# A change to a kernel

A Trainium2 kernel in Tile for eight cores. Each change is traced through the code before it is run; then its result is given, and at the end why.

## The inputs

From the reference program:

~~~python
kernel_name = 'mk_perceiver_d1_seqx_r2_19bc0a'
~~~

The reference program's inputs, by name, type and shape, before any split over the cores:

~~~text
x: bfloat16 [8, 64, 512]
ctx_1024: bfloat16 [8, 1601, 512]
L0_xattn_Wq: bfloat16 [512, 512]
L0_xattn_bq: bfloat16 [512]
L0_xattn_Wk: bfloat16 [512, 512]
L0_xattn_bk: bfloat16 [512]
L0_xattn_Wv: bfloat16 [512, 512]
L0_xattn_bv: bfloat16 [512]
L0_xattn_Wo: bfloat16 [512, 512]
L0_xattn_bo: bfloat16 [512]
L0_attn_W_qkv: bfloat16 [512, 1536]
L0_attn_b_qkv: bfloat16 [1536]
L0_attn_W_out: bfloat16 [512, 512]
L0_attn_b_out: bfloat16 [512]
L0_ffn_w_gate: bfloat16 [1408, 512]
L0_ffn_w_up: bfloat16 [1408, 512]
L0_ffn_w_down: bfloat16 [512, 1408]
~~~

## The kernel

This version passes the check below.

~~~python
import math
import ml_dtypes
import numpy as np
from concourse import bass, mybir
from concourse.libnrt import PhysicalAddress, get_dma_mask_from_physical, logical_to_physical_core_id
BF = mybir.dt.bfloat16
F32 = mybir.dt.float32
F16 = mybir.dt.float16
I16 = mybir.dt.int16
ACT = mybir.ActivationFunctionType
ALU = mybir.AluOpType
AXX = mybir.AxisListType.X
GROUPS = [list(range(8))]
ET = mybir.EngineType
AX = ("core_a", "core_b", "hbm")
D, T, H, I = 512, 64, 16, 1408
IS = I // 8
HALF_I = I // 2
GN = (96, 80)
HBLK = ((128, 128, 128), (128, 128, 64))
EPS = 1e-5
FLOOR = 1e-12
SC = 2.0**14
MAGIC = 1.5 * 2.0**23 * 512.0
BIG = 3.0e38
def input_shard_spec():
    return {
        "x": (AX, None, None),
        "ctx_1024": (AX, None, None),
        "L0_ffn_w_gate": (AX, None),
        "L0_ffn_w_up": (AX, None),
        "L0_ffn_w_down": (AX, None),
    }
def _dft():
    t = np.arange(T)
    r = np.arange(T)
    k = np.where(r <= 32, r, r - 32)
    ang = 2 * np.pi * np.outer(t, k) / T
    cosr = (r <= 32)[None, :]
    f1 = np.where(cosr, np.cos(ang), np.sin(ang)) / T
    f2 = np.where(cosr, np.sin(ang), np.cos(ang)) / T
    f2[:, [0, 32]] = 0.0
    w = np.where((k == 0) | (k == 32), 1.0, 2.0)[:, None]
    cosm = w * np.cos(ang.T) / T
    sinm = w * np.sin(ang.T) / T
    sgn = np.where(r <= 32, 1.0, -1.0)[:, None]
    sinm[[0, 32]] = 0.0
    a = np.concatenate([cosm, -sgn * sinm], 0) / (D // H) * T * T
    b = np.concatenate([cosm, sgn * sinm], 0) * T
    return f1, f2, a, b
def kernel(tc, ins, outs):
    nc = tc.nc
    out = outs[0]
    bf = ml_dtypes.bfloat16
    f1, f2, a_m, b_m = _dft()
    f_np = np.concatenate([f1, f1, f2], 1).astype(np.float16)
    pair = (np.arange(128)[:, None] % 64 == np.arange(128)[None, :] % 64).astype(np.float32)
    half_np = np.zeros((128, 2), np.float32)
    half_np[:64, 0] = 1.0
    half_np[64:, 1] = 1.0
    c32_np = np.concatenate([pair / D, a_m, half_np, T * np.eye(128)[:, :16]], 1).astype(np.float32)
    f_d = nc.inline_tensor(f_np, name="c_f")
    c32_d = nc.inline_tensor(c32_np, name="c_32")
    id_d = nc.inline_tensor(np.eye(128).astype(bf), name="c_id")
    b_d = nc.inline_tensor(b_m.astype(np.float16), name="c_b")
    def wview(ap):
        return ap.rearrange("(c p) n -> p c n", p=128)
    with (
        tc.sbuf_pool(name="sb", bufs=1) as sb,
        tc.psum_pool(name="pb", bufs=3) as pb,
        tc.psum_pool(name="pt", bufs=1) as ptp,
        tc.psum_pool(name="pw", bufs=1) as pwp,
        tc.psum_pool(name="psm", bufs=1) as psm,
        tc.psum_pool(name="pdm", bufs=1) as pdm,
    ):
        _n = [0]
        def S(shape, dt, name):
            return sb.tile(shape, dt, name=name)
        def PB(shape=(128, 512), dt=F32):
            _n[0] += 1
            return pb.tile(list(shape), dt, name=f"pb{_n[0]}", tag="pb")
        sm_bank = [psm.tile([128, 512], F32, name=f"sm{b}") for b in range(2)]
        dm_bank = pdm.tile([128, 512], F32, name="dm_bank")
        _c = [0, 0]
        def PS(p, n, b):
            o = _c[b]
            _c[b] += n
            return sm_bank[b][0:p, o:o + n]
        gath = S([128, 2, 4, 256], BF, "gath")
        wall = [S([128, 8, 8 * GN[gi]], BF, f"wall{gi}") for gi in range(2)]
        wsend = [S([128, 4, 2 * GN[gi]], BF, f"wsend{gi}") for gi in range(2)]
        wdall = S([128, 8, 6 * 128], BF, "wdall")
        wdsend = S([128, 6, 128], BF, "wdsend")
        raw = S([128, 3, 512], BF, "raw")
        rawd = S([128, HALF_I], BF, "rawd")
        eps_t = S([128, 1], F32, "eps_t")
        epf_t = S([128, 1], F32, "epf_t")
        onec = S([128, 1], BF, "onec")
        mx = S([H, 8], F32, "mx")
        scr = S([128, 512], BF, "scr")
        bx = S([128, 5, D], BF, "bx")
        bqkv = S([128, 3 * D], BF, "bqkv")
        row = S([128, 320], BF, "row")
        sdrow = S([128, T], F16, "sdrow")
        warm_t = S([128, D], BF, "warm_t")
        x_t = S([T, D], BF, "x_t")
        ctx_t = S([T, D], BF, "ctx_t")
        f_t = S([T, 192], F16, "f_t")
        c32 = S([128, 128 + 64 + 2 + 16], F32, "c32")
        ident_t = S([128, 128], BF, "ident")
        b_t = S([128, T], F16, "b_t")
        wk_t = S([128, 4, D], BF, "wk_t")
        wq_t = S([128, 4, D], BF, "wq_t")
        wv_t = S([128, 4, D], BF, "wv_t")
        wo_t = S([128, 4, D], BF, "wo_t")
        wqkv_t = S([128, 4, 3 * D], BF, "wqkv_t")
        wout_t = S([128, 4, D], BF, "wout_t")
        bout_b = S([128, 256], BF, "bout_b")
        pairD = c32[:, 0:128]
        a_t = c32[:, 128:192]
        hsel = c32[:, 192:194]
        eye16 = c32[0:16, 194:210]
        ident = ident_t[:]
        e1, e2, ones1 = row[:, 0:128], row[:, 128:256], row[:, 256:320]
        def warm(k, n=512):
            for _ in range(k):
                nc.tensor.matmul(dm_bank[:, 0:n], warm_t[:, 0:128], warm_t[:, 0:n], start=True, stop=True)
        with (
            tc.collective(replica_groups=GROUPS, shared_outs=[gath[:], wall[0][:], wall[1][:], wdall[:]], sems=5) as cc,
            tc.manual_schedule(engines={ET.PE, ET.Activation, ET.DVE, ET.Pool}),
        ):
            sem_gu = cc.sems[0:2]
            sem_d, sem_o = cc.sems[2], cc.sems[3:5]
            g, u, d = ins["L0_ffn_w_gate"], ins["L0_ffn_w_up"], ins["L0_ffn_w_down"]
            nc.sync.dma_start(out=x_t[:], in_=ins["x"][0])
            nc.scalar.dma_start(out=ctx_t[:], in_=ins["ctx_1024"][0, 0:T])
            nc.sync.dma_start(out=wk_t[:], in_=wview(ins["L0_xattn_Wk"][:]))
            wq_v = wview(ins["L0_xattn_Wq"][:])
            nc.sync.dma_start(out=wq_t[:, :, 0:256], in_=wq_v[:, :, 0:256])
            nc.sync.dma_start(out=wq_t[:, :, 256:512], in_=wq_v[:, :, 256:512])
            nc.sync.dma_start(out=c32[:], in_=c32_d[:])
            nc.sync.dma_start(out=raw[0:96, 0, :], in_=g[0:96, :])
            nc.sync.dma_start(out=raw[96:128, 0, :], in_=u[0:32, :])
            nc.sync.dma_start(out=wv_t[:], in_=wview(ins["L0_xattn_Wv"][:]))
            nc.sync.dma_start(out=raw[0:64, 1, :], in_=u[32:96, :])
            nc.sync.dma_start(out=raw[64:128, 1, :], in_=g[96:160, :])
            nc.sync.dma_start(out=wo_t[:], in_=wview(ins["L0_xattn_Wo"][:]))
            nc.sync.dma_start(out=raw[0:16, 2, :], in_=g[160:176, :])
            nc.sync.dma_start(out=raw[16:96, 2, :], in_=u[96:176, :])
            wqkv_v = wview(ins["L0_attn_W_qkv"][:])
            for k in (1, 2, 0):
                nc.sync.dma_start(out=wqkv_t[:, :, k * D:(k + 1) * D], in_=wqkv_v[:, :, k * D:(k + 1) * D])
            for h in range(2):
                nc.sync.dma_start(out=rawd[h * 64:(h + 1) * 64, :], in_=d[:, h * HALF_I:(h + 1) * HALF_I])
            nc.sync.dma_start(out=wout_t[:], in_=wview(ins["L0_attn_W_out"][:]))
            nc.vector.memset(eps_t[:], EPS)
            nc.vector.memset(bx[:, 0:2, :], 0.0)
            nc.vector.memset(warm_t[:], 0.0)
            nc.vector.memset(row[:], 0.0)
            nc.vector.memset(row[0:1, 0:1], 1.0)
            nc.vector.memset(row[0:1, 64:65], 1.0)
            nc.vector.memset(row[0:1, 128:129], 1.0)
            nc.vector.memset(row[0:1, 256:320], 1.0)
            nc.vector.memset(bx[:, 2:5, :], 0.0)
            nc.scalar.activation(scr[:, 0:1], eps_t[:], ACT.Sqrt)
            warm(5)
            nc.gpsimd.dma_start(out=f_t[:], in_=f_d[:])
            for i, nme in ((1, "bk"), (0, "bq"), (2, "bv"), (3, "bo")):
                nc.gpsimd.dma_start(out=bx[0:1, i, :], in_=ins["L0_xattn_" + nme][:].unsqueeze(0))
            nc.gpsimd.dma_start(out=bx[0:1, 4, :], in_=ins["L0_attn_b_out"][:].unsqueeze(0))
            nc.gpsimd.dma_start(out=b_t[:], in_=b_d[:])
            nc.gpsimd.dma_start(out=ident_t[:], in_=id_d[:])
            nc.gpsimd.memset(bqkv[:], 0.0)
            nc.gpsimd.dma_start(out=bqkv[0:1, :], in_=ins["L0_attn_b_qkv"][:].unsqueeze(0))
            nc.gpsimd.memset(wdsend[64:128, 5, :], 0.0)
            nc.gpsimd.memset(gath[:], 0.0)
            class Quant:
                def __init__(self, src, out_bf, nq, nb, tag, p=128, floor=FLOOR * SC, unit=1.0):
                    self.src, self.out, self.floor, self.p, self.unit = src, out_bf, floor, p, unit
                    self.am, self.sc, self.iv = [S([128, nq, nb], F32, v + tag)[0:p] for v in ("am", "sc", "iv")]
                    self.yt = S([128, nq, nb, 16], F16, "y" + tag)
                    self.y = self.yt[0:p]
                    self.shape = [p, nq, nb, 16]
                def bc(self, ap):
                    return ap.unsqueeze(3).to_broadcast(self.shape)
                def reduce(self, b=slice(None)):
                    nc.vector.tensor_reduce(self.am[:, :, b], self.src[:, :, b], AXX, ALU.max, apply_absolute_value=True)
                def f0(self):
                    nc.vector.tensor_scalar(self.sc, self.am, SC / 6.0 / self.unit, self.floor, ALU.mult, ALU.max)
                def f1(self):
                    nc.vector.reciprocal(self.iv, self.sc)
                def factors(self):
                    self.f0()
                    self.f1()
                def scale(self, eng, b=slice(None)):
                    y, src, iv = self.y[:, :, b], self.src[:, :, b], self.bc(self.iv)[:, :, b]
                    if self.unit == 1.0:
                        eng.tensor_tensor(y, src, iv, ALU.mult)
                    else:
                        eng.scalar_tensor_tensor(y, src, 1.0 / self.unit, iv, ALU.mult, ALU.mult)
                def round(self, exact_ties=False, cols=slice(None)):
                    yi = self.yt[0:self.p].rearrange("p q b k -> p (q b k)").bitcast(I16)[:, cols]
                    if exact_ties:
                        nc.vector.tensor_scalar(yi, yi, 255.0, None, ALU.add)
                        nc.vector.tensor_scalar(yi, yi, -512, None, ALU.bitwise_and)
                    else:
                        nc.vector.tensor_scalar(yi, yi, MAGIC, MAGIC, ALU.add, ALU.subtract)
                def rescale(self, eng, b=slice(None)):
                    eng.tensor_tensor(self.out[:, :, b], self.y[:, :, b], self.bc(self.sc)[:, :, b], ALU.mult)
            def v1(ap):
                return ap.rearrange("p (q b k) -> p q b k", q=1, k=16)
            rq_t = S([128, 3, 512], BF, "rq_t")
            WN = (128, 128, 96)
            W = [Quant(v1(raw[0:n, p, :]), v1(rq_t[0:n, p, :]), 1, 32, f"w{p}", p=n) for p, n in enumerate(WN)]
            rd_t = [S([128, 4 * GN[gi]], BF, f"rd{gi}") for gi in range(2)]
            rd_v = rawd[:].rearrange("p (q b k) -> p q b k", q=4, k=16)
            DQ = [
                Quant(rd_v[:, :, gi * 6:gi * 6 + GN[gi] // 16, :], rd_t[gi][:].rearrange("p (q b k) -> p q b k", q=4, k=16),
                      4, GN[gi] // 16, f"d{gi}")
                for gi in range(2)
            ]
            wps = {}
            def wtr(p):
                n = WN[p]
                ps = pwp.tile([128, 4, 128], BF, name=f"ptw{p}", tag="pw")
                for c in range(4):
                    nc.tensor.transpose(ps[:, c, 0:n], rq_t[0:n, p, c * 128:(c + 1) * 128], ident[0:n, 0:n])
                wps[p] = ps
            def wcopy(p, part=0):
                ps = wps[p]
                if p == 0:
                    nc.scalar.copy(wsend[0][:, :, 0:128], ps[:])
                elif p == 1 and part == 0:
                    nc.scalar.copy(wsend[0][:, :, 128:192], ps[:, :, 0:64])
                elif p == 1:
                    nc.scalar.copy(wsend[1][:, :, 0:64], ps[:, :, 64:128])
                else:
                    nc.scalar.copy(wsend[1][:, :, 64:160], ps[:, :, 0:96])
            def wcast(gi):
                inc = cc.remote_dma_broadcast_einops(
                    wall[gi][:], wsend[gi][:].rearrange("p c n -> p (c n)"), remote_sem=sem_gu[gi], repeat="R p f -> S p R f")
                return lambda: cc.wait_inc(sem_gu[gi], inc, acquire=[wall[gi][:]])
            def dtr(gi):
                ps = pwp.tile([128, 3, 128], BF, name=f"ptd{gi}", tag="pw")
                for b, n in enumerate(HBLK[gi]):
                    nc.tensor.transpose(ps[0:n, b, :], rd_t[gi][:, b * 128:b * 128 + n], ident)
                wps[3 + gi] = ps
            def dcopy(gi):
                ps = wps[3 + gi]
                if gi == 0:
                    nc.scalar.copy(wdsend[:, 0:3, :], ps[:])
                else:
                    nc.scalar.copy(wdsend[:, 3:5, :], ps[:, 0:2, :])
                    nc.scalar.copy(wdsend[0:64, 5, :], ps[0:64, 2, :])
            def pqf(ap):
                return ap.rearrange("k (p q f) -> k q p f", p=2, q=2)
            def half_mm(terms, ps=None, start=True, stop=True):
                ps = ps or PB((128, 256))
                for i, (lhs, w) in enumerate(terms):
                    for q in range(2):
                        nc.tensor.matmul(ps[q * 64:(q + 1) * 64, :].rearrange("t (p f) -> t p f", p=2), lhs, pqf(w)[:, q],
                                         start=start and i == 0, stop=stop and i == len(terms) - 1)
                return ps
            st = S([T, 6], F32, "st")
            mv = S([T, 2], F32, "mv")
            rs1 = S([T, 1], F32, "rs1")
            xn1 = S([T, D], F16, "xn1")
            nc.vector.bn_stats(out=st[:], in_=x_t[:])
            nc.vector.bn_aggr(out=mv[:], in_=st[:])
            nc.scalar.activation(rs1[:], mv[:, 1:2], ACT.Sqrt, bias=eps_t[0:T])
            nc.vector.reciprocal(rs1[:], rs1[:])
            nc.vector.tensor_scalar(xn1[:], x_t[:], mv[:, 0:1], rs1[:], ALU.subtract, ALU.mult)
            def dft(src, f, name, copy):
                ps = PB((128, 4, 128))
                for c in range(4):
                    nc.tensor.matmul(ps[:, c, :], src[:, c * 128:(c + 1) * 128], f, start=True, stop=True)
                r = S([128, 4, 128], F16, name)
                copy(r[:], ps[:])
                return r
            def proj(fT, w, e, bias, k0=0, n=D):
                ps = PB((128, n))
                ks = slice(k0, k0 + n)
                for c in range(4):
                    nc.tensor.matmul(ps[:], fT[:, c, :], w[:, c, ks], start=(c == 0), stop=False)
                nc.tensor.matmul(ps[:], e, bias[:, ks], start=False, stop=True)
                return ps
            nc.vector.memset(epf_t[:], EPS * (FLOOR * SC) ** 2)
            nc.vector.memset(onec[:], 1.0)
            nc.vector.memset(sdrow[:], 0.0)
            cF = dft(ctx_t, f_t[:, 64:192], "cF", nc.scalar.copy)
            warm(1)
            nc.scalar.activation(scr[0:T, 0:1], rs1[:], ACT.Exp, scale=0.0)
            xF = dft(xn1, f_t[:, 0:128], "xF", nc.vector.tensor_copy)
            kf_ps = [proj(cF, wk_t, e2, bx[:, 1, :], k * 256, 256) for k in range(2)]
            kf = S([128, D], F32, "kf")
            for k in range(2):
                nc.scalar.copy(kf[:, k * 256:(k + 1) * 256], kf_ps[k][:])
            qf_ps = [proj(xF, wq_t, e1, bx[:, 0, :], k * 256, 256) for k in range(2)]
            pr = S([128, D], F32, "pr")
            gm = S([128, H], F32, "gm")
            for k in range(2):
                ks = slice(k * 256, (k + 1) * 256)
                nc.vector.tensor_tensor(pr[:, ks], qf_ps[k][:], kf[:, ks], ALU.mult)
                nc.vector.tensor_reduce(gm[:, k * 8:(k + 1) * 8], pr[:, ks].rearrange("p (h d) -> p h d", d=32), AXX, ALU.add)
            warm(3)
            corr, corr_e = PS(H, T, 0), PS(H, T, 1)
            for o in (corr, corr_e):
                nc.tensor.matmul(o, gm[:], a_t, start=True, stop=True)
            W[0].reduce()
            bb_ps = PB((128, 256))
            half_mm([(ones1, bx[:, 4, :])], bb_ps)
            nc.scalar.copy(bout_b[:], bb_ps[:])
            x2_ps = ptp.tile([128, 256], F32, name="x2_ps", tag="pt")
            half_mm([(ident[0:T, 0:T], x_t[:]), (ones1, bx[:, 3, :])], x2_ps, stop=False)
            vf_ps = [proj(cF, wv_t, e2, bx[:, 2, :], k * 256, 256) for k in range(2)]
            vf = S([128, D], F16, "vf")
            nc.vector.max(mx[:], corr)
            nmx = S([H, 1], F32, "nmx")
            nc.vector.tensor_scalar(nmx[:], mx[:, 0:1], -1.0, None, ALU.mult)
            nc.vector.memset(mx[:, 4:8], BIG)
            mr = S([H, T], F32, "mr")
            nc.vector.match_replace(mr[:], mx[:], corr, BIG)
            W[0].f0()
            ex = S([H, T], F32, "ex")
            nc.scalar.activation(ex[:], corr_e, ACT.Exp, bias=nmx[:])
            for k in range(2):
                nc.scalar.copy(vf[:, k * 256:(k + 1) * 256], vf_ps[k][:])
            cw = S([H, T], F32, "cw")
            sm = S([H, 1], F32, "sm")
            nc.vector.scalar_tensor_tensor(cw[:], mr[:], BIG, ex[:], ALU.is_ge, ALU.mult, accum_out=sm[:])
            rsm = S([H, 1], F32, "rsm")
            nc.vector.reciprocal(rsm[:], sm[:])
            dg = S([H, H], F32, "dg")
            nc.vector.tensor_scalar(dg[:], eye16, rsm[:], None, ALU.mult)
            W[0].f1()
            W[0].scale(nc.gpsimd)
            cT_ps = PS(T, H, 1)
            nc.tensor.matmul(cT_ps, cw[:], dg[:], start=True, stop=True)
            cT = S([T, H], F16, "cT")
            nc.vector.tensor_copy(cT[:], cT_ps)
            warm(1)
            cf_ps = PS(128, H, 0)
            nc.tensor.matmul(cf_ps, f_t[:, 0:128], cT[:], start=True, stop=True)
            warm(2)
            yf = S([128, D], F16, "yf")
            oT = S([128, 4, T], F16, "oT")
            for k in range(2):
                ks = slice(k * 256, (k + 1) * 256)
                nc.vector.tensor_tensor(
                    yf[:, ks].rearrange("p (h d) -> p h d", d=32), vf[:, ks].rearrange("p (h d) -> p h d", d=32),
                    cf_ps[:, k * 8:(k + 1) * 8].unsqueeze(2).to_broadcast([128, 8, 32]), ALU.mult)
                oT_ps = PB((128, 2, T))
                for c in range(2):
                    kc = 2 * k + c
                    nc.tensor.matmul(oT_ps[:, c, :], yf[:, kc * 128:(kc + 1) * 128], b_t[:], start=True, stop=True)
                nc.scalar.copy(oT[:, 2 * k:2 * k + 2, :], oT_ps[:])
                if k == 0:
                    warm(1)
            nc.scalar.activation(scr[:, 1:2], oT[:, 3, 0:1], ACT.Sqrt, scale=0.0)
            W[0].round(True)
            W[0].rescale(nc.gpsimd)
            W[1].reduce()
            x2 = S([128, 256], F32, "x2")
            s2 = S([128, 2], F32, "s2")
            half_mm([(oT[:, c, :], wo_t[:, c, :]) for c in range(4)], x2_ps, start=False)
            wtr(0)
            wcopy(0)
            nc.vector.tensor_scalar(x2[:], x2_ps[:], 1.0, 0.0, ALU.mult, ALU.add, accum_out=s2[:, 0:1])
            W[1].factors()
            W[1].scale(nc.gpsimd)
            x2b = S([128, 256], F32, "x2b")
            nc.gpsimd.tensor_tensor(x2b[:], x2[:], bout_b[:], ALU.add)
            m2_ps = PS(128, 1, 1)
            nc.tensor.matmul(m2_ps, pairD, s2[:, 0:1], start=True, stop=True)
            xc = S([128, 256], BF, "xc")
            nc.vector.tensor_scalar(xc[:], x2[:], m2_ps, None, ALU.subtract)
            nc.scalar.activation(scr[:, 0:256], xc[:], ACT.Square, accum_out=s2[:, 1:2])
            W[2].reduce(slice(0, 16))
            def transpose2(src, name):
                ps = ptp.tile([128, 2, 128], BF, name="pt_" + name, tag="pt")
                for c in range(2):
                    nc.tensor.transpose(ps[:, c, :], src[:, c * 128:(c + 1) * 128], ident)
                r = S([128, 2, 128], BF, name)
                nc.vector.tensor_copy(r[:], ps[:])
                return lambda kc: r[:, kc // 2, (kc % 2) * 64:(kc % 2 + 1) * 64]
            xcT = transpose2(xc, "xcT")
            vr_ps = PS(128, 66, 0)
            nc.tensor.matmul(vr_ps[0:1, 0:64], s2[:, 1:2], pairD[:, 0:64], start=True, stop=True)
            nc.scalar.activation(sdrow[0:1, :], vr_ps[0:1, 0:64], ACT.Sqrt, bias=eps_t[0:1])
            def qkv_terms(k):
                cols = slice(k * D, (k + 1) * D)
                return [(xcT(c), wqkv_t[:, c, cols]) for c in range(4)] + [(sdrow[:], bqkv[:, cols])]
            k_ps = half_mm(qkv_terms(1))
            W[2].reduce(slice(16, 32))
            W[1].round(True)
            W[1].rescale(nc.gpsimd)
            W[2].factors()
            W[2].scale(nc.gpsimd)
            vt = qkv_terms(2)
            v_ps = half_mm(vt[:2], stop=False)
            nc.tensor.matmul(vr_ps[:, 64:65], pairD, s2[:, 1:2], start=True, stop=True)
            v512 = S([128, 1], F32, "v512")
            nc.vector.tensor_scalar(v512[:], vr_ps[:, 64:65], EPS, float(D), ALU.add, ALU.mult)
            DQ[0].reduce()
            ks = S([128, 1], F32, "ks")
            nc.scalar.activation(scr[:, 0:256], k_ps[:], ACT.Square, accum_out=ks[:])
            k_sb = S([128, 256], F32, "k_sb")
            nc.scalar.copy(k_sb[:], k_ps[:])
            half_mm(vt[2:], v_ps, start=False)
            kn_ps = PS(128, 1, 1)
            nc.tensor.matmul(kn_ps, pairD, ks[:], start=True, stop=True)
            lk = S([128, 1], F32, "lk")
            nc.scalar.activation(lk[:], kn_ps, ACT.Sqrt, scale=v512[:])
            kvp = S([128, 256], BF, "kvp")
            nc.vector.tensor_tensor(kvp[:], v_ps[:], k_sb[:], ALU.mult)
            nc.vector.reciprocal(lk[:], lk[:])
            rk = S([128, 2], BF, "rk")
            nc.vector.tensor_scalar(rk[:], hsel, lk[:], None, ALU.mult)
            DQ[0].factors()
            DQ[1].reduce()
            wtr(1)
            wcopy(1)
            wcopy(1, 1)
            qT_ps = [PB((128, 2, T)) for _ in range(2)]
            for j in range(4):
                js = slice(j * 128, (j + 1) * 128)
                for c in range(4):
                    nc.tensor.matmul(qT_ps[j // 2][:, j % 2, :], wqkv_t[:, c, js], xcT(c), start=(c == 0), stop=False)
                nc.tensor.matmul(qT_ps[j // 2][:, j % 2, :], bqkv[:, js], sdrow[:], start=False, stop=True)
            cast0 = wcast(0)
            DQ[0].scale(nc.gpsimd)
            kvT_ps = PS(128, 4, 0).rearrange("p (c h) -> p c h", c=2)
            for c in range(2):
                nc.tensor.matmul(kvT_ps[:, c, :], kvp[:, c * 128:(c + 1) * 128], rk[:], start=True, stop=True)
            qT = S([128, 4, T], BF, "qT")
            qsq = S([128, 4, T], BF, "qsq")
            oq = S([128, 4, T], BF, "oq")
            for c in range(2):
                cs = slice(2 * c, 2 * c + 2)
                nc.scalar.copy(qT[:, cs], qT_ps[c][:])
                nc.vector.tensor_tensor(
                    oq[:, cs], qT[:, cs], kvT_ps[:, c, :].unsqueeze(2).to_broadcast([128, 2, T]), ALU.mult)
            nc.scalar.activation(qsq[:], qT[:], ACT.Square)
            W[2].round(True)
            W[2].rescale(nc.gpsimd)
            DQ[1].factors()
            DQ[1].scale(nc.gpsimd)
            DQ[0].round(True)
            DQ[0].rescale(nc.gpsimd)
            y_ps = half_mm([(oq[:, c, :], wout_t[:, c, :]) for c in range(4)])
            qn_ps = PS(128, 1, 1)
            for c in range(4):
                for h in range(2):
                    nc.tensor.matmul(qn_ps[h * 64:(h + 1) * 64, :], qsq[:, c, :], onec[:], start=(c == 0), stop=(c == 3))
            rq = S([128, 1], F32, "rq")
            nc.scalar.activation(rq[:], qn_ps, ACT.Sqrt)
            nc.vector.reciprocal(rq[:], rq[:])
            wtr(2)
            wcopy(2)
            cast1 = wcast(1)
            x3 = S([128, 256], F32, "x3")
            s3 = S([128, 2], F32, "s3")
            nc.vector.scalar_tensor_tensor(x3[:], y_ps[:], rq[:], x2b[:], ALU.mult, ALU.add, accum_out=s3[:, 0:1])
            nc.scalar.activation(scr[:, 0:256], x3[:], ACT.Square, accum_out=s3[:, 1:2])
            KF = FLOOR * SC
            m3_ps, e3_ps = PS(128, 1, 0), PS(128, 1, 1)
            warm(1)
            nc.tensor.matmul(m3_ps, pairD, s3[:, 0:1], start=True, stop=True)
            nb3 = S([128, 1], F32, "nb3")
            nc.vector.scalar_tensor_tensor(nb3[:], m3_ps, m3_ps, eps_t[:], ALU.mult, ALU.subtract, reverse1=True)
            d3 = S([128, 256], F32, "d3")
            nc.vector.tensor_scalar(d3[:], x3[:], m3_ps, None, ALU.subtract)
            nc.tensor.matmul(e3_ps, pairD, s3[:, 1:2], start=True, stop=True)
            sd3 = S([128, 1], F32, "sd3")
            nc.scalar.activation(sd3[:], e3_ps, ACT.Sqrt, bias=nb3[:])
            dtr(0)
            dcopy(0)
            nc.scalar.activation(scr[:, 2:3], sd3[:], ACT.Silu, scale=0.0)
            xq = S([128, 256], BF, "xq")
            XQ = Quant(v1(d3[:]), v1(xq[:]), 1, 16, "x", floor=sd3[:], unit=KF)
            XQ.reduce()
            warm(3)
            XQ.factors()
            for k in range(2):
                XQ.scale(nc.vector, slice(k * 8, (k + 1) * 8))
            for k in range(2):
                XQ.round(cols=slice(k * 128, (k + 1) * 128))
            for k in range(2):
                XQ.rescale(nc.vector, slice(k * 8, (k + 1) * 8))
            r3 = S([128, 1], F32, "r3")
            nc.vector.reciprocal(r3[:], sd3[:])
            nc.vector.tensor_scalar(r3[:], r3[:], KF, None, ALU.mult)
            xqT = transpose2(xq, "xqT")
            DQ[1].round(True)
            DQ[1].rescale(nc.gpsimd)
            dtr(1)
            dcopy(1)
            inc_d = cc.remote_dma_broadcast_einops(
                wdall[:], wdsend[:].rearrange("p c n -> p (c n)"), remote_sem=sem_d, repeat="R p f -> S p R f")
            o_w = [w[:].rearrange("p r (c s n) -> p r c s n", c=4, s=2) for w in wall]
            hq = [S([128, 4 * GN[gi]], BF, f"hq{gi}") for gi in range(2)]
            hqT = [S([128, 3, 128], BF, f"hqT{gi}") for gi in range(2)]
            casts = [cast0, cast1]
            gus, HQ, hhs = [], [], []
            for gi in range(2):
                casts[gi]()
                n = GN[gi]
                gu = []
                for k in range(2):
                    ps = PB((128, 4 * n))
                    for c in range(4):
                        for h in range(2):
                            nc.tensor.matmul(ps[h * 64:(h + 1) * 64, :].rearrange("p (r n) -> p r n", r=4), xqT(c),
                                             o_w[gi][:, h * 4:h * 4 + 4, c, k, :], start=(c == 0), stop=(c == 3))
                    gu.append(ps)
                sg = S([128, 4 * n], F32, f"sg{gi}")
                nc.scalar.activation(sg[:], gu[0][:], ACT.Silu, scale=r3[:])
                hh = S([128, 4 * n], F32, f"hh{gi}")
                gus.append((gu[1], sg, hh))
                HQ.append(Quant(v1(hh[:]), v1(hq[gi][:]), 1, n // 4, f"h{gi}"))
            warm(5)
            def hmul(gi):
                up, sg, hh = gus[gi]
                nc.vector.scalar_tensor_tensor(hh[:], up[:], r3[:], sg[:], ALU.mult, ALU.mult)
            for gi in range(2):
                hmul(gi)
                HQ[gi].reduce()
                HQ[gi].factors()
                HQ[gi].scale(nc.vector)
                HQ[gi].round()
                HQ[gi].rescale(nc.vector)
            def htr(gi):
                ps = ptp.tile([128, 3, 128], BF, name=f"pth{gi}", tag="pt")
                pw = pwp.tile([128, 128], BF, name=f"ptg{gi}", tag="pw")
                m = HBLK[gi][2]
                for b in range(2):
                    nc.tensor.transpose(ps[:, b, :], hq[gi][:, b * 128:(b + 1) * 128], ident)
                nc.tensor.transpose(pw[0:m, :], hq[gi][:, 256:256 + m], ident)
                nc.scalar.copy(hqT[gi][:, 0:2, :], ps[:, 0:2, :])
                if gi == 0:
                    nc.scalar.copy(hqT[gi][:, 2, :], pw[:])
                else:
                    nc.vector.tensor_copy(hqT[gi][0:m, 2, :], pw[0:m, :])
            htr(0)
            htr(1)
            cc.wait_inc(sem_d, inc_d, acquire=[wdall[:]])
            wd5 = wdall[:].rearrange("p r (b h n) -> p r b h n", b=6, h=2)
            res = S([128, 2, 128], BF, "res")
            o_ps = [PB((128, 128)) for _ in range(2)]
            def down(gi, p):
                for b in range(3):
                    for hf in range(2):
                        n = HBLK[gi][b]
                        for q in range(2):
                            r0 = p * 4 + q * 2
                            nc.tensor.matmul(
                                o_ps[p][q * 64:(q + 1) * 64, :].rearrange("p (r n) -> p r n", r=2),
                                hqT[gi][0:n, b, hf * 64:(hf + 1) * 64], wd5[0:n, r0:r0 + 2, gi * 3 + b, hf, :],
                                start=(gi + b + hf == 0), stop=(gi == 1 and b == 2 and hf == 1))
            down(0, 0)
            down(0, 1)
            for p in range(2):
                down(1, p)
                nc.vector.tensor_tensor(res[:, p, :], o_ps[p][:], x3[:, p * 128:(p + 1) * 128], ALU.add)
            def phys(lg, arm):
                return PhysicalAddress.from_phys(logical_to_physical_core_id(lg, arm.node_id_4) % 128, node_id=arm.node_id_4)
            for arm in tc.SwitchCoreId([mybir.EngineType.Pool], n=128):
                lg = arm.logical
                me = lg % 8
                dpa = phys(lg - me, arm)
                mask = get_dma_mask_from_physical(arm.pa.phys, dpa.phys)
                for p in range(2):
                    for q in range(2):
                        cc.remote_dma(gath[(me % 2) * 64:(me % 2 + 1) * 64, p, me // 2, q * 128:(q + 1) * 128],
                                      res[q * 64:(q + 1) * 64, p, :], remote_sem=sem_o[p], pid=dpa.pnc,
                                      routing_id=dpa.rid, dma_engine_mask=mask)
                if me == 0:
                    need = 2 * sum(
                        bin(get_dma_mask_from_physical(phys(lg + s, arm).phys, dpa.phys)).count("1") for s in range(8))
                    for p in range(2):
                        cc.wait_inc(sem_o[p], need, acquire=[gath[:, p, :, :]])
            ov = out.rearrange("(b i) t (p f) -> p i t b f", i=2, p=2)
            for p in range(2):
                nc.sync.dma_start(out=ov[p], in_=gath[:, p])
~~~

## The check

Each version is built for the chip and then run in the instruction-level simulator with its race detector on. The run must end, and the outputs must be finite and agree with the reference within bounds. A version can fail by a data race, a semaphore race, a deadlock, NaN or inf, wrong values, a read of memory that it has not written, or a refusal by the build. The simulator fills memory that was never written with NaN and refuses most reads of bytes that still belong to an earlier tile. Tile gives a tile its slot at its first write; tiles of one tag take their slots in the order in which the code first writes them, while other ready work may be reordered; a deadlock over slots is found when the kernel is built.

## Change 1, to the kernel above

~~~diff
--- before.py
+++ after.py
@@ -133,8 +133,11 @@
             sem_d, sem_o = cc.sems[2], cc.sems[3:5]
             g, u, d = ins["L0_ffn_w_gate"], ins["L0_ffn_w_up"], ins["L0_ffn_w_down"]
             nc.sync.dma_start(out=x_t[:], in_=ins["x"][0])
-            nc.scalar.dma_start(out=ctx_t[:], in_=ins["ctx_1024"][0, 0:T])
-            nc.sync.dma_start(out=wk_t[:], in_=wview(ins["L0_xattn_Wk"][:]))
+            wk_v = wview(ins["L0_xattn_Wk"][:])
+            nc.sync.dma_start(out=wk_t[:, :, 0:256], in_=wk_v[:, :, 0:256])
+            nc.sync.dma_start(out=ctx_t[:], in_=ins["ctx_1024"][0, 0:T])
+            nc.sync.dma_start(out=f_t[:], in_=f_d[:])
+            nc.sync.dma_start(out=wk_t[:, :, 256:512], in_=wk_v[:, :, 256:512])
             wq_v = wview(ins["L0_xattn_Wq"][:])
             nc.sync.dma_start(out=wq_t[:, :, 0:256], in_=wq_v[:, :, 0:256])
             nc.sync.dma_start(out=wq_t[:, :, 256:512], in_=wq_v[:, :, 256:512])
@@ -149,9 +152,10 @@
             nc.sync.dma_start(out=raw[16:96, 2, :], in_=u[96:176, :])
             wqkv_v = wview(ins["L0_attn_W_qkv"][:])
             for k in (1, 2, 0):
+                if k == 0:
+                    for h in range(2):
+                        nc.sync.dma_start(out=rawd[h * 64:(h + 1) * 64, :], in_=d[:, h * HALF_I:(h + 1) * HALF_I])
                 nc.sync.dma_start(out=wqkv_t[:, :, k * D:(k + 1) * D], in_=wqkv_v[:, :, k * D:(k + 1) * D])
-            for h in range(2):
-                nc.sync.dma_start(out=rawd[h * 64:(h + 1) * 64, :], in_=d[:, h * HALF_I:(h + 1) * HALF_I])
             nc.sync.dma_start(out=wout_t[:], in_=wview(ins["L0_attn_W_out"][:]))
             nc.vector.memset(eps_t[:], EPS)
             nc.vector.memset(bx[:, 0:2, :], 0.0)
@@ -164,7 +168,6 @@
             nc.vector.memset(bx[:, 2:5, :], 0.0)
             nc.scalar.activation(scr[:, 0:1], eps_t[:], ACT.Sqrt)
             warm(5)
-            nc.gpsimd.dma_start(out=f_t[:], in_=f_d[:])
             for i, nme in ((1, "bk"), (0, "bq"), (2, "bv"), (3, "bo")):
                 nc.gpsimd.dma_start(out=bx[0:1, i, :], in_=ins["L0_xattn_" + nme][:].unsqueeze(0))
             nc.gpsimd.dma_start(out=bx[0:1, 4, :], in_=ins["L0_attn_b_out"][:].unsqueeze(0))
@@ -277,13 +280,14 @@
                 r = S([128, 4, 128], F16, name)
                 copy(r[:], ps[:])
                 return r
-            def proj(fT, w, e, bias, k0=0, n=D):
-                ps = PB((128, n))
-                ks = slice(k0, k0 + n)
-                for c in range(4):
-                    nc.tensor.matmul(ps[:], fT[:, c, :], w[:, c, ks], start=(c == 0), stop=False)
-                nc.tensor.matmul(ps[:], e, bias[:, ks], start=False, stop=True)
-                return ps
+            def proj(fT, w, e, bias):
+                pss = [PB((128, 256)) for _ in range(2)]
+                for k, ps in enumerate(pss):
+                    for c in range(4):
+                        nc.tensor.matmul(ps[:], fT[:, c, :], w[:, c, k * 256:(k + 1) * 256], start=(c == 0), stop=False)
+                for k, ps in enumerate(pss):
+                    nc.tensor.matmul(ps[:], e, bias[:, k * 256:(k + 1) * 256], start=False, stop=True)
+                return pss
             nc.vector.memset(epf_t[:], EPS * (FLOOR * SC) ** 2)
             nc.vector.memset(onec[:], 1.0)
             nc.vector.memset(sdrow[:], 0.0)
@@ -291,11 +295,11 @@
             warm(1)
             nc.scalar.activation(scr[0:T, 0:1], rs1[:], ACT.Exp, scale=0.0)
             xF = dft(xn1, f_t[:, 0:128], "xF", nc.vector.tensor_copy)
-            kf_ps = [proj(cF, wk_t, e2, bx[:, 1, :], k * 256, 256) for k in range(2)]
+            kf_ps = proj(cF, wk_t, e2, bx[:, 1, :])
             kf = S([128, D], F32, "kf")
             for k in range(2):
                 nc.scalar.copy(kf[:, k * 256:(k + 1) * 256], kf_ps[k][:])
-            qf_ps = [proj(xF, wq_t, e1, bx[:, 0, :], k * 256, 256) for k in range(2)]
+            qf_ps = proj(xF, wq_t, e1, bx[:, 0, :])
             pr = S([128, D], F32, "pr")
             gm = S([128, H], F32, "gm")
             for k in range(2):
@@ -312,7 +316,7 @@
             nc.scalar.copy(bout_b[:], bb_ps[:])
             x2_ps = ptp.tile([128, 256], F32, name="x2_ps", tag="pt")
             half_mm([(ident[0:T, 0:T], x_t[:]), (ones1, bx[:, 3, :])], x2_ps, stop=False)
-            vf_ps = [proj(cF, wv_t, e2, bx[:, 2, :], k * 256, 256) for k in range(2)]
+            vf_ps = proj(cF, wv_t, e2, bx[:, 2, :])
             vf = S([128, D], F16, "vf")
             nc.vector.max(mx[:], corr)
             nmx = S([H, 1], F32, "nmx")
@@ -363,8 +367,6 @@
             x2 = S([128, 256], F32, "x2")
             s2 = S([128, 2], F32, "s2")
             half_mm([(oT[:, c, :], wo_t[:, c, :]) for c in range(4)], x2_ps, start=False)
-            wtr(0)
-            wcopy(0)
             nc.vector.tensor_scalar(x2[:], x2_ps[:], 1.0, 0.0, ALU.mult, ALU.add, accum_out=s2[:, 0:1])
             W[1].factors()
             W[1].scale(nc.gpsimd)
@@ -372,6 +374,8 @@
             nc.gpsimd.tensor_tensor(x2b[:], x2[:], bout_b[:], ALU.add)
             m2_ps = PS(128, 1, 1)
             nc.tensor.matmul(m2_ps, pairD, s2[:, 0:1], start=True, stop=True)
+            wtr(0)
+            wcopy(0)
             xc = S([128, 256], BF, "xc")
             nc.vector.tensor_scalar(xc[:], x2[:], m2_ps, None, ALU.subtract)
             nc.scalar.activation(scr[:, 0:256], xc[:], ACT.Square, accum_out=s2[:, 1:2])
@@ -417,18 +421,14 @@
             rk = S([128, 2], BF, "rk")
             nc.vector.tensor_scalar(rk[:], hsel, lk[:], None, ALU.mult)
             DQ[0].factors()
-            DQ[1].reduce()
-            wtr(1)
-            wcopy(1)
-            wcopy(1, 1)
             qT_ps = [PB((128, 2, T)) for _ in range(2)]
             for j in range(4):
+                if j == 2:
+                    wtr(1)
                 js = slice(j * 128, (j + 1) * 128)
                 for c in range(4):
                     nc.tensor.matmul(qT_ps[j // 2][:, j % 2, :], wqkv_t[:, c, js], xcT(c), start=(c == 0), stop=False)
                 nc.tensor.matmul(qT_ps[j // 2][:, j % 2, :], bqkv[:, js], sdrow[:], start=False, stop=True)
-            cast0 = wcast(0)
-            DQ[0].scale(nc.gpsimd)
             kvT_ps = PS(128, 4, 0).rearrange("p (c h) -> p c h", c=2)
             for c in range(2):
                 nc.tensor.matmul(kvT_ps[:, c, :], kvp[:, c * 128:(c + 1) * 128], rk[:], start=True, stop=True)
@@ -438,22 +438,24 @@
             for c in range(2):
                 cs = slice(2 * c, 2 * c + 2)
                 nc.scalar.copy(qT[:, cs], qT_ps[c][:])
+                if c == 0:
+                    wcopy(1)
                 nc.vector.tensor_tensor(
                     oq[:, cs], qT[:, cs], kvT_ps[:, c, :].unsqueeze(2).to_broadcast([128, 2, T]), ALU.mult)
+            cast0 = wcast(0)
+            DQ[0].scale(nc.gpsimd)
             nc.scalar.activation(qsq[:], qT[:], ACT.Square)
             W[2].round(True)
             W[2].rescale(nc.gpsimd)
-            DQ[1].factors()
-            DQ[1].scale(nc.gpsimd)
-            DQ[0].round(True)
-            DQ[0].rescale(nc.gpsimd)
-            y_ps = half_mm([(oq[:, c, :], wout_t[:, c, :]) for c in range(4)])
+            y_ps = half_mm([(oq[:, c, :], wout_t[:, c, :]) for c in range(2)], stop=False)
             qn_ps = PS(128, 1, 1)
             for c in range(4):
                 for h in range(2):
                     nc.tensor.matmul(qn_ps[h * 64:(h + 1) * 64, :], qsq[:, c, :], onec[:], start=(c == 0), stop=(c == 3))
+            half_mm([(oq[:, c, :], wout_t[:, c, :]) for c in range(2, 4)], y_ps, start=False)
             rq = S([128, 1], F32, "rq")
             nc.scalar.activation(rq[:], qn_ps, ACT.Sqrt)
+            wcopy(1, 1)
             nc.vector.reciprocal(rq[:], rq[:])
             wtr(2)
             wcopy(2)
@@ -462,6 +464,7 @@
             s3 = S([128, 2], F32, "s3")
             nc.vector.scalar_tensor_tensor(x3[:], y_ps[:], rq[:], x2b[:], ALU.mult, ALU.add, accum_out=s3[:, 0:1])
             nc.scalar.activation(scr[:, 0:256], x3[:], ACT.Square, accum_out=s3[:, 1:2])
+            DQ[1].reduce()
             KF = FLOOR * SC
             m3_ps, e3_ps = PS(128, 1, 0), PS(128, 1, 1)
             warm(1)
@@ -473,13 +476,15 @@
             nc.tensor.matmul(e3_ps, pairD, s3[:, 1:2], start=True, stop=True)
             sd3 = S([128, 1], F32, "sd3")
             nc.scalar.activation(sd3[:], e3_ps, ACT.Sqrt, bias=nb3[:])
-            dtr(0)
-            dcopy(0)
             nc.scalar.activation(scr[:, 2:3], sd3[:], ACT.Silu, scale=0.0)
             xq = S([128, 256], BF, "xq")
             XQ = Quant(v1(d3[:]), v1(xq[:]), 1, 16, "x", floor=sd3[:], unit=KF)
             XQ.reduce()
             warm(3)
+            DQ[1].factors()
+            DQ[1].scale(nc.gpsimd)
+            DQ[0].round(True)
+            DQ[0].rescale(nc.gpsimd)
             XQ.factors()
             for k in range(2):
                 XQ.scale(nc.vector, slice(k * 8, (k + 1) * 8))
@@ -493,6 +498,8 @@
             xqT = transpose2(xq, "xqT")
             DQ[1].round(True)
             DQ[1].rescale(nc.gpsimd)
+            dtr(0)
+            dcopy(0)
             dtr(1)
             dcopy(1)
             inc_d = cc.remote_dma_broadcast_einops(
~~~

### Trace

1. The hunks in order:
   - Loads: `wk_t` split in two halves; `ctx_t` and `f_t` moved to `nc.sync`; `rawd` loads moved before the k=0 slice of `wqkv_t`; the Pool load of `f_t` dropped.
   - `proj` now opens two `pb` tiles, runs both weight loops, then both bias matmuls; three callers altered.
   - `wtr(0)`/`wcopy(0)` moved after the `m2_ps` matmul.
   - `DQ[1].reduce()`, `wtr(1)`, both `wcopy(1...)`, `cast0` and `DQ[0].scale` moved later (tag `pw`, `wsend`, `sem_gu[0]`).
   - `y_ps` split around the `qn_ps` matmuls.
   - `DQ[1].factors`/`scale` and `DQ[0].round`/`rescale` moved after `XQ.reduce()`.
   - `dtr(0)`/`dcopy(0)` moved to just before `dtr(1)`.

2. Loads. Are all bytes written before their first read? `wk_t[:, :, 0:256]` and `[:, :, 256:512]` cover columns 0 to 511 over all four chunks. `f_t` is [64,192] F16 from a float16 constant, so no cast is asked of the hardware path, which the Trainium skill's DMA page says cannot cast. `ctx_t` is BF as before, and queues are legal. The loop `(1, 2, 0)` reaches `k == 0` on its third trip, issues h=0 (partitions 0..63) and h=1 (64..127) of `rawd`, then the Q slice. Each buffer still has its one full set of writers, traced ahead of its readers, so Tile derives the waits. Transfers of the split halves target disjoint columns.

3. Does two-at-once `proj` exhaust `pb` (3 slots, one bank each)? First-write order: cF=1, xF=2, kf0=3, kf1=4, qf0=5, qf1=6, bb=7, vf0=8, vf1=9, oT0=10, oT1=11, k=12, v=13, qT0=14, qT1=15, y=16, gu 17 to 20, o 21 and 22.
   - kf1 needs slot 1: the cF copy on ACT precedes it.
   - qf0 needs slot 2: DVE's xF copy precedes it. qf1 needs kf0, released by the ACT copy; that copy needs kf0's bias matmul, which PE issues before qf.
   - bb needs kf1's copy. vf0 and vf1 need qf0 and qf1, released by the two DVE `pr` products, which wait only on kf and qf.
   - Both live pairs need two slots, never four, and no release depends on a later PE instruction.

   The first-write order within a pair is k=0 then k=1, matching the old numbering.

4. Can the interleaved accumulation groups of `proj` clear each other? By the PSUM page of the Trainium skill, `first_mm` clears the whole 2 KiB bank in the written quadrants. The two tiles are separate slots, so separate banks. Per tile: c=0 with start, c=1..3 without, then the bias without start and with stop. Five terms land as before. The bias slice `k * 256:(k + 1) * 256` equals the former `ks` for k=0 (0..255) and k=1 (256..511). The callers pass the same weight and bias tensors. No clearing crosses.

5. `wtr(0)` after `m2_ps`. PE waits for `s2[:, 0:1]` from DVE, which waits for `x2_ps` only, already issued. Then `wtr(0)` needs `rq_t` part 0, from Pool's `W[0].rescale`, issued earlier. ACT runs `wcopy(0)` and then the Square of `xc`. DVE's `xc` needs `m2_ps`, not ACT. `W[1].scale` on Pool and `x2b` precede nothing that ACT must supply. No ring forms.

6. Tag `pw`, one slot. First writes: ptw0, ptw1, ptw2, ptd0, ptd1, ptg0, ptg1.
   - ptw1 is now written at j=2 of the qT loop. It needs `wcopy(0)` (earlier on ACT) and `rq_t` part 1 from `W[1].rescale` (earlier on Pool).
   - Its readers: `wcopy(1)` on ACT at c=0, after the copy of `qT_ps[0]`, and `wcopy(1, 1)` after the Sqrt into `rq`.
   - ptw2 waits for `wcopy(1, 1)`. That ACT instruction waits behind Sqrt of `qn_ps`, whose matmuls PE issues before `wtr(2)`. Those need `qsq`, from ACT's earlier Square. Closed.
   - ptd0 needs `wcopy(2)`, ptd1 needs `dcopy(0)`, ptg0 needs `dcopy(1)`: each reader is ahead on ACT.

7. The j loop by hand: j=0 and j=1 finish in `qT_ps[0]`; at j=2 transposes go to the `pw` bank; then j=2, j=3 fill `qT_ps[1]`. A transpose clears bits only in its own bank. qT0 takes oT1's slot (copied by ACT), qT1 takes k's slot (ACT Square and copy both earlier). y takes v's slot, released by DVE's `kvp`.

8. `cast0`: are all bytes of `wsend[0]` ready? Columns 0..127 come from `wcopy(0)`, 128..191 from `wcopy(1)` at c=0; `wcast(0)` follows the loop. `wsend[1]`: 0..63 from `wcopy(1, 1)`, 64..159 from `wcopy(2)`, both before `wcast(1)`. The count and semaphore `sem_gu[0]` are unchanged, and `casts[0]()` still waits before reading `wall[0]`. Even if Pool issues the cast and stalls, `wcopy(1)` depends on PE and on Pool's earlier `W[1].rescale`. `cast1` depends on `W[2].rescale`, which precedes it on Pool. That closes the ring.

9. Split `y_ps`: first call c=0,1 with start at i=0 and `stop=False`; second call c=2,3 with `start=False`, so i=0 carries no start, and stop at c=3. Each q writes its own 64-partition half, its own quadrants. Between them only `qn_ps` in `sm_bank[1]` is written. All four terms sum. The `qn_ps` column keeps its c=0 start per half, and nothing else starts in that bank until c=3 is done. `PS` calls keep their order, so offsets are the same.

10. Quantisers. `DQ[0]`: reduce, factors (DVE), scale (Pool, after `cast0`), round (DVE), rescale (Pool). `DQ[1]`: reduce after `s3`, factors, scale, then round and rescale after `xqT`. Each step reads only tiles written earlier in program order: `am`, `sc`, `iv`, `y`. Could DVE's `DQ[0].round` stall for ever? It waits on Pool's `DQ[0].scale`, which is ahead of `DQ[0].rescale`; Pool's preceding `cast0` was closed in step 8. `XQ.factors` merely comes after.

11. `dtr(0)` reads `rd_t[0]`, complete after `DQ[0].rescale`; `dtr(1)` reads `rd_t[1]` after `DQ[1].rescale`. `dcopy(0)` writes blocks 0..2, `dcopy(1)` 3, 4 and the lower 64 partitions of 5; the upper 64 keep the memset. The `inc_d` broadcast follows all. ptd0 has HBLK rows of 128 each, so its full copy reads written bytes.

12. Weighing: the riskiest new access is `wtr(1)` inside the qT loop with `wcopy(1, 1)` delayed behind the `qn_ps` Sqrt, since `pw` has one slot. The lines that close it are the `qn_ps` matmuls, issued on PE before `wtr(2)`. No unordered access, lost byte or changed sum was found; the forecast is a pass.

Verdict before the run: it passes the check (chance of passing: 92 in 100).

### Result

The version passed the check.

## Why change 1 passed

A near version read memory that it had not written, or went out of bounds:

~~~text
concourse.bass_interp.WorkerFailure: Worker process crashed during simulation: 3 (exit code 1), 7 (exit code 1)
Worker 3 raised RuntimeError: Attempt to read data for sbuf tensor wsend0_118 (id: 9) accessed memory that's partially uninitialized
(The other workers' errors are in this exception's `raised`, and on stderr.)
~~~

From that version to this one:

~~~diff
--- before.py
+++ after.py
@@ -430,6 +430,4 @@
                     nc.tensor.matmul(qT_ps[j // 2][:, j % 2, :], wqkv_t[:, c, js], xcT(c), start=(c == 0), stop=False)
                 nc.tensor.matmul(qT_ps[j // 2][:, j % 2, :], bqkv[:, js], sdrow[:], start=False, stop=True)
-            cast0 = wcast(0)
-            DQ[0].scale(nc.gpsimd)
             kvT_ps = PS(128, 4, 0).rearrange("p (c h) -> p c h", c=2)
             for c in range(2):
@@ -445,4 +443,6 @@
                 nc.vector.tensor_tensor(
                     oq[:, cs], qT[:, cs], kvT_ps[:, c, :].unsqueeze(2).to_broadcast([128, 2, T]), ALU.mult)
+            cast0 = wcast(0)
+            DQ[0].scale(nc.gpsimd)
             nc.scalar.activation(qsq[:], qT[:], ACT.Square)
             W[2].round(True)
~~~

The place most easily broken is the broadcast of `wsend[0]`. The change moves the copy of its columns 128 to 191 out of the block before the qT loop and into the later loop, as `wcopy(1)` under `if c == 0:` after `nc.scalar.copy(qT[:, cs], qT_ps[c][:])`. The line that keeps this right is `cast0 = wcast(0)`, placed after that loop.

`wcopy(0)` fills columns 0 to 127 and `wcopy(1)` fills 128 to 191, so all 192 columns of each of the four chunks are traced as written before the send reads `wsend[gi][:]`.

The near version differs only in having `cast0 = wcast(0)` and `DQ[0].scale(nc.gpsimd)` straight after the qT matmuls, ahead of `wcopy(1)`. The send then had only `wcopy(0)` as an earlier writer. Tile takes dependencies from the order of the code, so no edge to the later copy could make the send wait. The message names the tensor: "sbuf tensor wsend0_118 ... partially uninitialized", which fits 64 of 192 columns unwritten. That rule comes from the code's order and the message.

The second delayed piece, `wcopy(1, 1)`, stands before `wtr(2)` and `cast1 = wcast(1)`, so `wsend[1]` has columns 0 to 63 and 64 to 159 before its send.

On a chip. No chip run of this version is shown, and a pass in the simulator leaves that open.

The trace in hindsight. The forecast was right. Step 8 decided it: it split `wsend[0]` into columns 0..127 and 128..191 and put both copies before `wcast(0)`, exactly where the near version failed. Step 12 ranked another access riskiest, the one-slot `pw` tag around `wtr(1)`; the near run shows the send was the tighter place, though step 6's slot order recounts correctly. Step 2's opening "`wk_t[:, :, 0:256]` and `[:, :, 256:512]`" covers 512 columns as said. Step 3's 22 `pb` tiles and three-slot reuse recount the same. One clause of step 8 is false as worded: `casts[0]()` does not itself wait. It only declares the count that `sem_gu[0]` will gain, and the later reads of `wall[0]`, named in `acquire=`, are what wait for it, so the step's conclusion stands. The pass settles the slot-cycle doubts of steps 3, 5 and 6 for the build, and the unwritten-byte doubts of steps 8 and 11 in the simulator.

To carry over. When a copy that fills part of a send buffer is moved later, list every column range of that buffer and check that each writer still stands before the broadcast in the code, since Tile orders the send only after writers already traced.
